# A change to a kernel

A Trainium2 kernel in Tile for eight cores. Each change is traced through the code before it is run; then its result is given, and at the end why.

## The inputs

From the reference program:

~~~python
kernel_name = 'mk_flamingo_gated_d1_seqx_r4_dae9aa'
~~~

The reference program's inputs, by name, type and shape, before any split over the cores:

~~~text
x: bfloat16 [64, 128, 256]
ctx_1024: bfloat16 [64, 128, 256]
mask_BxSxS2_ff1: bfloat16 [64, 128, 128]
g_xattn: bfloat16 [1]
g_ffn: bfloat16 [1]
L0_xattn_Wq: bfloat16 [256, 256]
L0_xattn_bq: bfloat16 [256]
L0_xattn_Wk: bfloat16 [256, 256]
L0_xattn_bk: bfloat16 [256]
L0_xattn_Wv: bfloat16 [256, 256]
L0_xattn_bv: bfloat16 [256]
L0_xattn_Wo: bfloat16 [256, 256]
L0_xattn_bo: bfloat16 [256]
L0_ffn_gate_w: bfloat16 [8, 256]
L0_ffn_w_gate: bfloat16 [8, 1024, 256]
L0_ffn_w_up: bfloat16 [8, 1024, 256]
L0_ffn_w_down: bfloat16 [8, 256, 1024]
~~~

## The kernel

This version passes the check below.

~~~python
import numpy as np
from concourse import mybir
from concourse.replica_groups import get_cc_xor_peer_info
F32 = mybir.dt.float32
BF = mybir.dt.bfloat16
AF = mybir.ActivationFunctionType
OP = mybir.AluOpType
AX = mybir.AxisListType
ALL8 = ("core_a", "core_b", "hbm")
NB = 8
GB = 4
NG = 2
E = 8
K = 32
def input_shard_spec():
    return {
        "x": (ALL8, None, None),
        "ctx_1024": (ALL8, None, None),
        "mask_BxSxS2_ff1": (ALL8, None, None),
        "L0_ffn_w_gate": (ALL8, None, None),
        "L0_ffn_w_up": (ALL8, None, None),
        "L0_ffn_w_down": (ALL8, None, None),
    }
def _consts():
    c = np.zeros((128, 256), np.float32)
    c[:, 0:128] = np.eye(128)
    p = np.arange(128)
    c[:, 128] = 0.25 * ((p // 16) % 2 == 0)
    c[:, 129] = 0.25 * ((p // 16) % 2 == 1)
    c[:, 130:162] = np.arange(1, 33)[None, :]
    return c
class Plan:
    WIRE = 0.16
    def __init__(self, slots):
        self.slots = dict(slots)
        self.tasks = {}
    def add(self, name, where, deps, fn, acq=(), rel=(), at=0.0):
        self.tasks[name] = dict(name=name, where=where, deps=list(deps), fn=fn, acq=acq, rel=rel, at=at, n=len(self.tasks))
    def order(self):
        T = self.tasks
        outs = {n: [] for n in T}
        for n, t in T.items():
            for d in t["deps"]:
                outs[d].append(n)
        rank = {}
        for n in sorted(T, key=lambda n: -T[n]["n"]):
            stack = [n]
            while stack:
                m = stack[-1]
                todo = [o for o in outs[m] if o not in rank]
                if todo:
                    stack += todo
                    continue
                stack.pop()
                rank[m] = min(T[m]["where"].values()) + max([rank[o] + self.WIRE for o in outs[m]], default=0.0)
        free, done, now, left = {}, {}, 0.0, set(T)
        slots, busy = dict(self.slots), []
        seq = []
        while left:
            for f in sorted(b for b in busy if b[0] <= now):
                busy.remove(f)
                for tag in f[1]:
                    slots[tag] += 1
            ready = []
            for n in left:
                t = T[n]
                if t["at"] <= now and all(d in done and done[d] + self.WIRE <= now for d in t["deps"]):
                    ready.append(n)
            ready.sort(key=lambda n: (-rank[n], T[n]["n"]))
            for n in ready:
                t = T[n]
                need = {}
                for tag in t["acq"]:
                    need[tag] = need.get(tag, 0) + 1
                if any(slots[tag] < c for tag, c in need.items()):
                    continue
                best = None
                for e, d in t["where"].items():
                    if free.get(e, 0.0) <= now and (best is None or d < best[1]):
                        best = (e, d)
                if best is None:
                    continue
                e, d = best
                for tag, c in need.items():
                    slots[tag] -= c
                free[e] = done[n] = now + d
                busy.append((now + d + self.WIRE, t["rel"]))
                left.discard(n)
                seq.append((now, e, n))
            now = round(now + 0.02, 4)
            assert now < 1000.0, sorted(left, key=lambda n: T[n]["n"])[:20]
        return [(e, n) for _, e, n in seq], seq
def kernel(tc, ins, outs):
    nc = tc.nc
    PE, DVE, ACT, POOL, SP = nc.tensor, nc.vector, nc.scalar, nc.gpsimd, nc.sync
    groups = [list(range(8))]
    x_in, ctx_in, mask_in = ins["x"], ins["ctx_1024"], ins["mask_BxSxS2_ff1"]
    out = outs[0]
    table = nc.inline_tensor(_consts(), name="ktable")
    with (
        tc.sbuf_pool(name="big", bufs=1) as big,
        tc.sbuf_pool(name="work", bufs=2) as wk,
        tc.psum_pool(name="psA", bufs=4) as psA,
        tc.psum_pool(name="psB", bufs=1) as psB,
    ):
        def t(shape, dt, name):
            return big.tile(shape, dt, name=name)
        early_cm = tc.sbuf_pool(name="early", bufs=1)
        early = early_cm.__enter__()
        def te(shape, dt, name):
            return early.tile(shape, dt, name=name)
        wnat = te([128, 3, 8, 256], BF, "wnat")
        xs = te([128, NB, 256], BF, "xs")
        xnT, cT, qEO, kT = {}, {}, {}, {}
        wT = te([128, 4, 2, 256], BF, "wT")
        cs = te([128, NB, 256], BF, "cs")
        mb = te([128, NB, 128], BF, "mb")
        cst = t([128, 256], F32, "cst")
        wproj = te([128, 4, 2, 256], BF, "wproj")
        gw = te([8, 256], BF, "gw")
        bqk = t([128, 2, 2], BF, "bqk")
        bvT = t([128, 2], BF, "bvT")
        bo_b = te([128, 256], BF, "bo_b")
        gg = t([128, 2], BF, "gg")
        def wload(eng, i):
            nm = ("Wq", "Wk", "Wv", "Wo")[i]
            eng.dma_start(out=wproj[:, i], in_=ins["L0_xattn_" + nm][:, :].rearrange("(n p) d -> p n d", p=128))
        def bload(eng, dst, src, g):
            eng.dma_start(out=dst[:, g * GB:(g + 1) * GB], in_=src[g * GB:(g + 1) * GB].rearrange("b p d -> p b d"))
        def eload(eng, w):
            if w < 2:
                eng.dma_start(out=wnat[:, w], in_=ins[("L0_ffn_w_gate", "L0_ffn_w_up")[w]][0].rearrange("(n p) d -> p n d", p=128))
            else:
                eng.dma_start(out=wnat[:, 2].rearrange("p (a n) d -> p a (n d)", a=2),
                              in_=ins["L0_ffn_w_down"][0].rearrange("(a p) i -> p a i", p=128))
        bload(SP, xs, x_in, 0)
        ACT.dma_start(out=cst[:], in_=table[:, :])
        wload(SP, 1)
        bload(ACT, cs, ctx_in, 0)
        with nc.allow_non_contiguous_dma(reason="small bias columns"):
            SP.dma_start(out=bqk[:, 1], in_=ins["L0_xattn_bk"][:].rearrange("(c p) -> p c", p=128))
            SP.dma_start(out=bqk[:, 0], in_=ins["L0_xattn_bq"][:].rearrange("(c p) -> p c", p=128))
            wload(SP, 0)
            wload(SP, 2)
            SP.dma_start(out=gg[:, 0:1], in_=ins["g_xattn"][:].partition_broadcast(128))
            SP.dma_start(out=gg[:, 1:2], in_=ins["g_ffn"][:].partition_broadcast(128))
            SP.dma_start(out=bvT[:], in_=ins["L0_xattn_bv"][:].rearrange("(c p) -> p c", p=128))
        eload(SP, 0)
        bload(SP, mb, mask_in, 0)
        eload(SP, 1)
        wload(SP, 3)
        SP.dma_start(out=bo_b[:], in_=ins["L0_xattn_bo"][:].partition_broadcast(128))
        bload(SP, xs, x_in, 1)
        bload(SP, cs, ctx_in, 1)
        bload(SP, mb, mask_in, 1)
        eload(SP, 2)
        SP.dma_start(out=gw[:], in_=ins["L0_ffn_gate_w"][:, :])
        order = tc.manual_schedule(engines={mybir.EngineType.DVE, mybir.EngineType.Activation, mybir.EngineType.PE, mybir.EngineType.Pool})
        order.__enter__()
        ident = t([128, 128], BF, "ident")
        identf = cst[:, 0:128]
        sE, sO = cst[:, 128:129], cst[:, 129:130]
        iota = cst[:, 130:162]
        ph = t([128, 8], F32, "ph")
        DVE.memset(ph[:], -0.5)
        euler = t([128, GB, 8], F32, "euler")
        DVE.memset(euler[:], float(np.exp(1.0)))
        va = te([128, NB, 16, 17], BF, "va")
        POOL.memset(va[:, :, :, 16:17], 1.0)
        warm = t([128, 1], F32, "warm")
        ACT.activation(warm[:], ph[:, 0:1], AF.Exp)
        tg = t([128, 2], F32, "tg")
        bqk_f = t([128, 2, 2], F32, "bqk_f")
        bqE = t([128, 2], F32, "bqE")
        bqO = t([128, 2], F32, "bqO")
        xb = t([128, NB, 256], F32, "xb")
        x1 = xb
        brow = te([128, 256], F32, "brow")
        wall = [t([128, 8, 2048], BF, f"wall{i}") for i in range(3)]
        xinT = [t([128, 2, E, GB * K], BF, f"xinT{g}") for g in range(NG)]
        GT = [t([128, E, 128], BF, f"GT{g}") for g in range(NG)]
        gwT = t([128, 2, 8], BF, "gwT")
        rden = t([128, NB, 16], F32, "rden")
        xn2 = [wk.tile([128, GB, 256], BF, name=f"xn2_{g}", bufs=1) for g in range(NG)]
        xe = wk.tile([128, E, 256], BF, name="xe", bufs=1)
        L = {}
        wown = {}
        plan = Plan({"tr": 2, "mm": 2, "S": 4, "pt": 2, "at": 2, "aT": 1, "sg": 2, "hT": 2})
        def task(name, where, deps, fn, acq=(), rel=(), at=0.0):
            plan.add(name, where, deps, fn, acq, rel, at)
        def trps():
            return psB.tile([128, 1024], BF, name="tr", tag="tr", bufs=2)
        def mmps():
            return psB.tile([128, 512], F32, name="mm", tag="mm", bufs=2)
        def copy(e, dst, src):
            if e == "D":
                DVE.tensor_copy(dst, src)
            else:
                ACT.copy(dst, src)
        def pair(ap):
            return ap.rearrange("p (a b) -> p a b", a=2)
        for name, at in dict(x0=3.3, cst=3.0, W1=4.2, c0=5.0, bqk=5.4, W0=5.7, W2=6.1, gg=6.4, bv=6.8, e0=8.9, mb0=9.7, e1=11.2,
                             W3=11.6, bo=11.8, x1=12.6, c1=13.4, mb1=14.1, e2=15.7, gw=15.8).items():
            task(name, {"load": 0.0}, [], None, at=at)
        task("ident", {"D": 0.14}, ["cst"], lambda e: DVE.tensor_copy(ident[:], cst[:, 0:128]))
        def f(e):
            DVE.tensor_copy(bqk_f[:], bqk[:])
            DVE.tensor_scalar(bqE[:], bqk_f[:, 0], sE, None, OP.mult)
            DVE.tensor_scalar(bqO[:], bqk_f[:, 0], sO, None, OP.mult)
        task("bias", {"D": 0.45}, ["bqk", "cst"], f)
        task("tanh", {"A": 0.1}, ["gg"], lambda e: ACT.activation(tg[:], gg[:], AF.Tanh))
        for w in (1, 0, 2, 3):
            def f(e, w=w):
                L["wp", w] = p = trps()
                for dk in range(2):
                    for ot in range(2):
                        PE.transpose(p[:, (dk * 2 + ot) * 128:(dk * 2 + ot + 1) * 128], wproj[:, w, ot, dk * 128:(dk + 1) * 128], ident[:])
            task(f"wt{w}", {"P": 0.3}, ["ident", f"W{w}"], f, acq=("tr",))
            def f(e, w=w):
                src = pair(L.pop(("wp", w))[:, 0:512])
                if w < 3:
                    copy(e, wT[:, w], src)
                else:
                    DVE.tensor_scalar(wT[:, 3], src, tg[:, 0:1], None, OP.mult)
            task(f"w{w}", {"D": 0.34, "A": 0.49} if w < 3 else {"D": 0.4}, [f"wt{w}"] + (["tanh"] if w == 3 else []), f, rel=("tr",))
        for g in range(NG):
            def f(e, g=g):
                L["mv", g] = mv = wk.tile([128, GB, 2], F32, name="mv1")
                sts = [wk.tile([128, 6], F32, name=f"st1{bl}", bufs=1) for bl in range(GB)]
                for bl in range(GB):
                    DVE.bn_stats(sts[bl][:], xs[:, g * GB + bl])
                for bl in range(GB):
                    DVE.bn_aggr(mv[:, bl], sts[bl][:])
                L["ve", g] = ve = wk.tile([128, GB], F32, name="ve1")
                DVE.tensor_scalar(ve[:], mv[:, :, 1], 1e-5, None, OP.add)
            task(f"ln{g}", {"D": 1.95}, [f"x{g}"], f)
            def f(e, g=g):
                L["rs", g] = rs = wk.tile([128, GB], F32, name="rs1")
                POOL.tensor_tensor(rs[:], L.pop(("ve", g))[:], ph[:, 0:GB], OP.pow)
            task(f"lp{g}", {"G": 1.0}, [f"ln{g}"], f)
            def f(e, g=g):
                L["xn", g] = xn = early.tile([128, GB, 256], BF, name="xn1", tag="xn1", bufs=1)
                mv, rs = L.pop(("mv", g)), L.pop(("rs", g))
                for bl in range(GB):
                    DVE.tensor_scalar(xn[:, bl], xs[:, g * GB + bl], mv[:, bl, 0:1], rs[:, bl:bl + 1], OP.subtract, OP.mult)
            task(f"la{g}", {"D": 1.03}, [f"lp{g}"] + (["xt0"] if g else []), f)
            for which, dep, store in (("c", f"c{g}", cT), ("x", f"la{g}", xnT)):
                def f(e, g=g, which=which):
                    src = cs[:, g * GB:(g + 1) * GB] if which == "c" else L.pop(("xn", g))[:]
                    L["t" + which, g] = p = trps()
                    for dk in range(2):
                        for bl in range(GB):
                            PE.transpose(p[:, dk * 512 + bl * 128: dk * 512 + (bl + 1) * 128], src[:, bl, dk * 128:(dk + 1) * 128], ident[:])
                task(f"{which}t{g}", {"P": 0.55}, [dep, "ident"], f, acq=("tr",))
                def f(e, g=g, which=which, store=store):
                    store[g] = early.tile([128, 2, 512], BF, name=which + "T", tag=which + "T", bufs=1)
                    copy(e, store[g][:], pair(L.pop(("t" + which, g))[:]))
                old = {"c": ["k0,0p", "k0,1p", "v0,0p", "v0,1p"], "x": ["q0,0p", "q0,1p"]}[which] if g else []
                task(f"{which}T{g}", {"D": 0.6, "A": 0.9}, [f"{which}t{g}"] + old, f, rel=("tr",))
            for c in range(2):
                def f(e, g=g, c=c):
                    L["k", g, c] = p = mmps()
                    for dk in range(2):
                        PE.matmul(p[:], lhsT=wT[:, 1, dk, c * 128:(c + 1) * 128], rhs=cT[g][:, dk], start=dk == 0, stop=dk == 1)
                task(f"k{g},{c}p", {"P": 0.5}, [f"cT{g}", "w1"], f, acq=("mm",))
                def f(e, g=g, c=c):
                    if g not in kT:
                        kT[g] = early.tile([128, 2, 512], BF, name=f"kT{g}", tag=("kT", "wproj")[g], bufs=1)
                    p = L.pop(("k", g, c))
                    if e == "A":
                        ACT.activation(kT[g][:, c], p[:], AF.Identity, bias=bqk_f[:, 1, c:c + 1])
                    else:
                        DVE.tensor_scalar(kT[g][:, c], p[:], bqk_f[:, 1, c:c + 1], None, OP.add)
                task(f"k{g},{c}", {"A": 0.57, "D": 0.62}, [f"k{g},{c}p", "bias"] + (["wt3"] if g else []), f, rel=("mm",))
                def f(e, g=g, c=c):
                    L["q", g, c] = p = mmps()
                    for dk in range(2):
                        PE.matmul(p[:], lhsT=wT[:, 0, dk, c * 128:(c + 1) * 128], rhs=xnT[g][:, dk], start=dk == 0, stop=dk == 1)
                task(f"q{g},{c}p", {"P": 0.5}, [f"xT{g}", "w0"], f, acq=("mm",))
                for par in range(2):
                    def f(e, g=g, c=c, par=par):
                        if g not in qEO:
                            qEO[g] = early.tile([128, 2, GB, 2, 128], BF, name=f"qEO{g}", tag=("qEO", "cs")[g], bufs=1)
                        pv = L["q", g, c][:].rearrange("p (b q) -> p b q", b=GB)
                        sc, bi = ((sE, bqE), (sO, bqO))[par]
                        if e == "A":
                            ACT.activation(qEO[g][:, c, :, par], pv, AF.Identity, bias=bi[:, c:c + 1], scale=sc)
                        else:
                            DVE.tensor_scalar(qEO[g][:, c, :, par], pv, sc, bi[:, c:c + 1], OP.mult, OP.add)
                    deps = [f"q{g},{c}p", "bias"] + (["ct1"] if g else []) + ([f"q{g},{c},0"] if par else [])
                    task(f"q{g},{c},{par}", {"A": 0.67, "D": 0.72}, deps, f, rel=("mm",) if par else ())
            for h in range(2):
                def f(e, g=g, h=h):
                    L["v", g, h] = p = mmps()
                    for bb in range(2):
                        bl = h * 2 + bb
                        for dk in range(2):
                            PE.matmul(p[:, bb * 256:(bb + 1) * 256], lhsT=cT[g][:, dk, bl * 128:(bl + 1) * 128], rhs=wT[:, 2, dk], start=dk == 0, stop=dk == 1)
                task(f"v{g},{h}p", {"P": 0.52}, [f"cT{g}", "w2"], f, acq=("mm",))
                def f(e, g=g, h=h):
                    b = g * GB + h * 2
                    copy(e, va[:, b:b + 2, :, 0:16], L.pop(("v", g, h))[:].rearrange("p (b h d) -> p b h d", b=2, h=16))
                task(f"v{g},{h}", {"D": 0.6, "A": 0.66}, [f"v{g},{h}p"], f, rel=("mm",))
            def f(e, g=g):
                POOL.tensor_scalar(mb[:, g * GB:(g + 1) * GB], mb[:, g * GB:(g + 1) * GB], 1e9, -1e9, OP.mult, OP.add)
            task(f"mask{g}", {"G": 0.6}, [f"mb{g}"], f)
        def f(e):
            L["brow"] = pb = mmps()
            for dk in range(2):
                PE.matmul(pb[:, 0:256], lhsT=bvT[:, dk:dk + 1].to_broadcast([128, 128]), rhs=wT[:, 3, dk], start=dk == 0, stop=dk == 1)
        task("browp", {"P": 0.3}, ["bv", "w3"], f, acq=("mm",))
        task("brow", {"D": 0.4}, ["browp", "bo", "tanh"],
             lambda e: DVE.scalar_tensor_tensor(brow[:], bo_b[:], tg[:, 0:1], L.pop("brow")[:, 0:256], OP.mult, OP.add), rel=("mm",))
        for b in range(NB):
            task(f"xb{b}", {"G": 0.63}, ["brow", f"x{b // GB}"], lambda e, b=b: POOL.tensor_tensor(xb[:, b], xs[:, b], brow[:], OP.add))
        def f(e):
            L["gw"] = p = trps()
            for dk in range(2):
                PE.transpose(p[:, dk * 8:(dk + 1) * 8], gw[:, dk * 128:(dk + 1) * 128], ident[0:8, 0:8])
        task("gwt", {"P": 0.1}, ["gw", "ident"], f, acq=("tr",))
        task("gwT", {"D": 0.1, "A": 0.1}, ["gwt"], lambda e: copy(e, gwT[:], pair(L.pop("gw")[:, 0:16])), rel=("tr",))
        col = tc.collective(replica_groups=groups, shared_outs=[w[:] for w in wall], sems=3)
        cc = col.__enter__()
        for w in range(3):
            for h in range(2):
                def f(e, w=w, h=h):
                    L["e", w, h] = p = trps()
                    for i in range(8):
                        if w < 2:
                            src = wnat[:, w, i, h * 128:(h + 1) * 128]
                        else:
                            ik = h * 4 + i // 2
                            src = wnat[:, 2].rearrange("p (a n) d -> p a (n d)", a=2)[:, i % 2, ik * 128:(ik + 1) * 128]
                        PE.transpose(p[:, i * 128:(i + 1) * 128], src, ident[:])
                task(f"et{w},{h}", {"P": 0.55}, [f"e{w}", "ident"], f, acq=("tr",))
                def f(e, w=w, h=h):
                    if w not in wown:
                        wown[w] = early.tile([128, 2048], BF, name="wown", tag="wown", bufs=2)
                    copy(e, wown[w][:, h * 1024:(h + 1) * 1024], L.pop(("e", w, h))[:])
                task(f"ew{w},{h}", {"D": 0.6, "A": 0.9}, [f"et{w},{h}"] + (["ag0", "ew1,0", "ew1,1"] if w == 2 else []), f, rel=("tr",))
            def f(e, w=w):
                L["inc", w] = cc.remote_dma_broadcast_einops(wall[w][:], wown[w][:], remote_sem=cc.sems[w], repeat="R p c -> S p R c")
            task(f"share{w}", {"G": 0.1}, [f"ew{w},0", f"ew{w},1"] + ([f"share{w - 1}"] if w else []), f)
            task(f"ag{w}", {"bulk": 11.65}, [f"share{w}", "e2"], None)
            task(f"wall{w}", {"load%d" % w: 2.0}, [f"ag{w}"], None)
        for b in range(NB):
            g, bl = b // GB, b % GB
            for j in range(4):
                def f(e, b=b, j=j):
                    L["S", b, j] = S = psA.tile([128, 512], F32, name="S", tag="S")
                    PE.matmul(S[:], lhsT=mb[:, b], rhs=ident[:].unsqueeze(1).to_broadcast([128, 4, 128]), start=True, stop=False)
                prev = [f"m{b},{j - 1}"] if j else ([f"s{b - 1}"] if b else [])
                need = [f"mask{g}", "ident"] + ([] if j else [f"k{g},0", f"k{g},1", f"q{g},0,1", f"q{g},1,1"])
                task(f"m{b},{j}", {"P": 0.265}, need + prev, f, acq=("S",))
            def f(e, b=b, g=g, bl=bl):
                for c in range(2):
                    for j in range(4):
                        r = slice(32 * j, 32 * j + 32)
                        PE.matmul(L["S", b, j][:, c * 256:(c + 1) * 256], lhsT=kT[g][r, c, bl * 128:(bl + 1) * 128], rhs=qEO[g][r, c, bl], start=False, stop=c == 1)
            task(f"s{b}", {"P": 0.5}, [f"m{b},3"], f)
            for j in range(4):
                def f(e, b=b, j=j):
                    if j == 0:
                        if b < 6:
                            L["pt", b] = early.tile([128, 4, 512], BF, name="pt", tag="pt", bufs=2)
                        else:
                            if b == 6:
                                L["ptx"] = early.tile([128, 3, 4, 512], BF, name="ptx", tag="wnat", bufs=1)
                            L["pt", b] = L["ptx"][:, b - 6]
                    ACT.activation(L["pt", b][:, j], L.pop(("S", b, j))[:], AF.Exp)
                task(f"p{b},{j}", {"A": 0.48}, [f"s{b}"] + ([f"p{b},{j - 1}"] if j else []) + (["et2,0", "et2,1"] if b > 5 else []), f,
                     acq=("pt",) if j == 0 and b < 6 else (), rel=("S",))
            def f(e, b=b):
                pt = L.pop(("pt", b))
                L["o", b] = o = psB.tile([128, 16, 32], F32, name="mm", tag="mm", bufs=2)
                for j in range(4):
                    for c in range(2):
                        for par in range(2):
                            h = 8 * c + 2 * j + par
                            PE.matmul(o[:, h, 0:17], lhsT=pt[:, j, c * 256 + par * 128: c * 256 + (par + 1) * 128], rhs=va[:, b, h], start=True, stop=True)
            task(f"o{b}", {"P": 0.45}, [f"p{b},{j}" for j in range(4)] + [f"v{g},{bl // 2}"], f, acq=("mm",), rel=("pt",) if b < 6 else ())
            def f(e, b=b):
                o = L.pop(("o", b))
                DVE.reciprocal(rden[:, b], o[:, :, 16])
                L["at", b] = at = wk.tile([128, 16, 16], BF, name="at")
                DVE.tensor_tensor(at[:], o[:, :, 0:16], rden[:, b].unsqueeze(2).to_broadcast([128, 16, 16]), OP.mult)
            task(f"a{b}", {"D": 0.63}, [f"o{b}"], f, acq=("at",), rel=("mm",))
            def f(e, b=b):
                at = L.pop(("at", b))
                L["ta", b] = p = trps()
                for dk in range(2):
                    PE.transpose(p[:, dk * 128:(dk + 1) * 128], at[:].rearrange("p h d -> p (h d)")[:, dk * 128:(dk + 1) * 128], ident[:])
            task(f"ta{b}", {"P": 0.14}, [f"a{b}"], f, acq=("tr",), rel=("at",))
            def f(e, b=b):
                L["aT", b] = aT = wk.tile([128, 2, 128], BF, name="aT", bufs=1)
                copy(e, aT[:], pair(L.pop(("ta", b))[:, 0:256]))
            task(f"aT{b}", {"D": 0.2, "A": 0.3}, [f"ta{b}"], f, acq=("aT",), rel=("tr",))
            def f(e, b=b):
                aT = L.pop(("aT", b))
                L["y", b] = p = mmps()
                for dk in range(2):
                    PE.matmul(p[:, 0:256], lhsT=aT[:, dk], rhs=wT[:, 3, dk], start=dk == 0, stop=dk == 1)
            task(f"y{b}", {"P": 0.27}, [f"aT{b}", "w3"], f, acq=("mm",), rel=("aT",))
            task(f"r{b}", {"D": 0.34}, [f"y{b}", f"xb{b}"],
                 lambda e, b=b: DVE.tensor_tensor(x1[:, b], L.pop(("y", b))[:, 0:256], xb[:, b], OP.add), rel=("mm",))
            def f(e, b=b):
                st = wk.tile([128, 6], F32, name="st2")
                DVE.bn_stats(st[:], x1[:, b])
                L["mv2", b] = mv = wk.tile([128, 2], F32, name="mv2", bufs=4)
                DVE.bn_aggr(mv[:], st[:])
                L["ve2", b] = ve = wk.tile([128, 1], F32, name="ve2", bufs=4)
                DVE.tensor_scalar(ve[:], mv[:, 1:2], 1e-5, None, OP.add)
            task(f"ls{b}", {"D": 0.75}, [f"r{b}"], f)
            def f(e, b=b):
                L["rs2", b] = rs = wk.tile([128, 1], F32, name="rs2", bufs=4)
                POOL.tensor_tensor(rs[:], L.pop(("ve2", b))[:], ph[:, 0:1], OP.pow)
            task(f"lq{b}", {"G": 0.51}, [f"ls{b}"], f)
            task(f"lb{b}", {"D": 0.34}, [f"lq{b}"],
                 lambda e, b=b, g=g, bl=bl: DVE.tensor_scalar(xn2[g][:, bl], x1[:, b], L.pop(("mv2", b))[:, 0:1], L.pop(("rs2", b))[:], OP.subtract, OP.mult))
            def f(e, b=b, g=g, bl=bl):
                L["tn", b] = p = trps()
                for dk in range(2):
                    PE.transpose(p[:, dk * 128:(dk + 1) * 128], xn2[g][:, bl, dk * 128:(dk + 1) * 128], ident[:])
            task(f"tn{b}", {"P": 0.14}, [f"lb{b}"], f, acq=("tr",))
            def f(e, b=b, g=g, bl=bl):
                if ("x2T", g) not in L:
                    L["x2T", g] = wk.tile([128, 2, GB, 128], BF, name="x2T", bufs=1)
                copy(e, L["x2T", g][:, :, bl], pair(L.pop(("tn", b))[:, 0:256]))
            task(f"xT2{b}", {"D": 0.2, "A": 0.3}, [f"tn{b}"] + (["lg0"] if g else []), f, rel=("tr",))
        for g in range(NG):
            def f(e, g=g):
                L["lg", g] = pl = mmps()
                for bl in range(GB):
                    for dk in range(2):
                        PE.matmul(pl[:, bl * 8:(bl + 1) * 8], lhsT=L["x2T", g][:, dk, bl], rhs=gwT[:, dk], start=dk == 0, stop=dk == 1)
            task(f"lg{g}", {"P": 0.25}, [f"xT2{g * GB + i}" for i in range(GB)] + ["gwT"], f, acq=("mm",))
            def f(e, g=g):
                lg = L.pop(("lg", g))[:, 0:GB * 8].rearrange("p (b e) -> p b e", b=GB)
                mx = wk.tile([128, GB], F32, name="mx")
                DVE.tensor_reduce(mx[:], lg, AX.X, OP.max)
                L["df", g] = df = wk.tile([128, GB, 8], F32, name="df", bufs=1)
                DVE.tensor_tensor(df[:], lg, mx[:].unsqueeze(2).to_broadcast([128, GB, 8]), OP.subtract)
            task(f"ra{g}", {"D": 0.35}, [f"lg{g}"], f, rel=("mm",))
            def f(e, g=g):
                L["ex", g] = ex = wk.tile([128, GB, 8], F32, name="ex", bufs=1)
                df = L.pop(("df", g))
                if g == 0:
                    ACT.activation(ex[:], df[:], AF.Exp)
                else:
                    POOL.tensor_tensor(ex[:], euler[:], df[:], OP.pow)
            task(f"rb{g}", {"A": 0.12} if g == 0 else {"G": 4.6}, [f"ra{g}"], f)
            def f(e, g=g):
                ex = L.pop(("ex", g))
                sm = wk.tile([128, GB], F32, name="sm")
                DVE.tensor_reduce(sm[:], ex[:], AX.X, OP.add)
                rsm = wk.tile([128, GB], F32, name="rsm")
                DVE.reciprocal(rsm[:], sm[:])
                L["af", g] = af = wk.tile([128, GB, 8], F32, name="af", bufs=1)
                DVE.tensor_tensor(af[:], ex[:], rsm[:].unsqueeze(2).to_broadcast([128, GB, 8]), OP.mult)
            task(f"rc{g}", {"D": 0.56}, [f"rb{g}"], f)
            def f(e, g=g):
                L["afg", g] = afg = wk.tile([128, GB * 8], BF, name="afg")
                POOL.tensor_scalar(afg[:], L["af", g][:].rearrange("p b e -> p (b e)"), tg[:, 1:2], None, OP.mult)
            task(f"rg{g}", {"G": 0.34}, [f"rc{g}", "tanh"], f)
            def f(e, g=g):
                L["pa", g] = pa = mmps()
                PE.transpose(pa[0:32, 0:128], L["af", g][:].rearrange("p b e -> p (b e)"), identf)
            task(f"rd{g}", {"P": 0.2}, [f"rc{g}"], f, acq=("mm",))
            def f(e, g=g):
                L["w0", g] = w0 = wk.tile([32, 128], F32, name="w0", bufs=1)
                DVE.tensor_copy(w0[:], L.pop(("pa", g))[0:32, 0:128])
            task(f"re{g}", {"D": 0.2}, [f"rd{g}"], f, rel=("mm",))
            for r in range(4):
                def f(e, g=g, r=r):
                    w0 = L["w0", g]
                    m8 = wk.tile([32, 8], F32, name="m8")
                    DVE.max(m8[:], w0[:])
                    DVE.match_replace(w0[:], m8[:], w0[:], -1.0)
                task(f"rk{g},{r}", {"D": 0.53}, [f"rk{g},{r - 1}" if r else f"re{g}"], f)
            def f(e, g=g):
                w0 = L.pop(("w0", g))
                sel = wk.tile([32, 128], F32, name="sel", bufs=1)
                DVE.tensor_scalar(sel[:], w0[:], 0.0, None, OP.is_lt)
                cum = wk.tile([32, 128], F32, name="cum", bufs=1)
                DVE.tensor_tensor_scan(cum[:], cst[0:32, 130:131].to_broadcast([32, 128]), sel[:], 0.0, OP.mult, OP.add)
                L["pm", g] = pm = wk.tile([32, 128], F32, name="pm", bufs=1)
                DVE.tensor_tensor(pm[:], cum[:], sel[:], OP.mult)
            task(f"rl{g}", {"D": 0.9}, [f"rk{g},3"], f)
            def f(e, g=g):
                L["pp", g] = pp = mmps()
                PE.transpose(pp[:, 0:32], L.pop(("pm", g))[:], identf[0:32, 0:32])
            task(f"rm{g}", {"P": 0.15}, [f"rl{g}"], f, acq=("mm",))
            def f(e, g=g):
                L["pos", g] = pos = wk.tile([128, GB, E], F32, name="pos", bufs=1)
                DVE.tensor_copy(pos[:], L.pop(("pp", g))[:, 0:32].rearrange("p (b e) -> p b e", b=GB))
            task(f"rn{g}", {"D": 0.1}, [f"rm{g}"], f, rel=("mm",))
            for bl in range(GB):
                def f(e, g=g, bl=bl):
                    if bl == 0:
                        L["P", g] = wk.tile([128, GB, E, K], BF, name="P", bufs=1)
                    DVE.tensor_tensor(L["P", g][:, bl], iota.unsqueeze(1).to_broadcast([128, E, K]), L["pos", g][:, bl].unsqueeze(2).to_broadcast([128, E, K]), OP.is_equal)
                old = [f"gt0,{i}" for i in range(GB)] + [f"ga0,{i}" for i in range(GB)] if g and bl == 0 else []
                task(f"P{g},{bl}", {"D": 0.34}, [f"P{g},{bl - 1}" if bl else f"rn{g}"] + old, f)
                def f(e, g=g, bl=bl):
                    if bl == 0:
                        L["Gt", g] = wk.tile([128, E, GB, K], BF, name="Gt", bufs=1)
                    POOL.tensor_tensor(L["Gt", g][:, :, bl], L["P", g][:, bl], L["afg", g][:, bl * 8:(bl + 1) * 8].unsqueeze(2).to_broadcast([128, E, K]), OP.mult)
                task(f"gt{g},{bl}", {"G": 0.58}, [f"P{g},{bl}", f"rg{g}"] + ([f"gt{g},{bl - 1}"] if bl else []) + (["gT0p"] if g else []), f)
                def f(e, g=g, bl=bl):
                    L["px", g, bl] = px = mmps()
                    for dk in range(2):
                        PE.matmul(px[:, dk * 256:(dk + 1) * 256], lhsT=xn2[g][:, bl, dk * 128:(dk + 1) * 128], rhs=L["P", g][:, bl].rearrange("p e k -> p (e k)"), start=True, stop=True)
                task(f"ga{g},{bl}", {"P": 0.3}, [f"P{g},{bl}", f"lb{g * GB + bl}"], f, acq=("mm",))
                task(f"ge{g},{bl}", {"D": 0.6, "A": 0.49}, [f"ga{g},{bl}"],
                     lambda e, g=g, bl=bl: copy(e, xinT[g][:, :, :, bl * K:(bl + 1) * K], L.pop(("px", g, bl))[:].rearrange("p (a e k) -> p a e k", a=2, e=E)), rel=("mm",))
            def f(e, g=g):
                L["gT", g] = p = trps()
                for ex in range(E):
                    PE.transpose(p[:, ex * 128:(ex + 1) * 128], L["Gt", g][:, ex].rearrange("p b k -> p (b k)"), ident[:])
            task(f"gT{g}p", {"P": 0.55}, [f"gt{g},{i}" for i in range(GB)], f, acq=("tr",))
            task(f"gT{g}", {"D": 0.6, "A": 0.9}, [f"gT{g}p"], lambda e, g=g: copy(e, GT[g][:], L.pop(("gT", g))[:].rearrange("p (e t) -> p e t", e=E)), rel=("tr",))
        def f(e):
            for w in range(3):
                cc.wait_inc(cc.sems[w], L["inc", w], acquire=[wall[w][:]])
            col.__exit__(None, None, None)
        task("gathered", {"none": 0.0}, ["share2"], f)
        for k in range(2 * E):
            g, ex = divmod(k, E)
            for ig in range(2):
                def f(e, k=k, g=g, ex=ex, ig=ig):
                    if ig == 0:
                        L["hT", k] = wk.tile([128, 8, 128], BF, name="hT", bufs=2)
                    pg = psA.tile([128, 4, 128], F32, name="S", tag="S")
                    pu = psA.tile([128, 4, 128], F32, name="S", tag="S")
                    L["gu", k, ig] = pg, pu
                    for w, pw in ((0, pg), (1, pu)):
                        for i4 in range(4):
                            it = ig * 4 + i4
                            for dk in range(2):
                                PE.matmul(pw[:, i4], lhsT=wall[w][:, ex, dk * 1024 + it * 128: dk * 1024 + (it + 1) * 128], rhs=xinT[g][:, dk, ex], start=dk == 0, stop=dk == 1)
                deps = [f"gu{k},0"] if ig else [f"gu{k - 1},1"] if k else ["gathered", "wall0", "wall1"]
                if ex == 0 and ig == 0:
                    deps += [f"ge{g},{i}" for i in range(GB)]
                task(f"gu{k},{ig}", {"P": 1.06}, deps, f, acq=("S", "S") + (("hT",) if ig == 0 else ()))
                def f(e, k=k, ig=ig):
                    L["sg", k, ig] = sg = wk.tile([128, 4, 128], BF, name="sg", bufs=2)
                    ACT.activation(sg[:], L["gu", k, ig][0][:], AF.Silu)
                task(f"si{k},{ig}", {"A": 0.48}, [f"gu{k},{ig}"] + ([f"p{NB - 1},3", "rb0"] if k == 0 and ig == 0 else []) + ([f"si{k - 1 + ig},{1 - ig}"] if k or ig else []), f, acq=("sg",), rel=("S",))
                def f(e, k=k, ig=ig):
                    _, pu = L.pop(("gu", k, ig))
                    DVE.tensor_tensor(L["hT", k][:, ig * 4:(ig + 1) * 4], L.pop(("sg", k, ig))[:], pu[:], OP.mult)
                task(f"mu{k},{ig}", {"D": 0.61}, [f"si{k},{ig}"], f, rel=("S", "sg"))
            def f(e, k=k, ex=ex):
                hT = L.pop(("hT", k))
                L["pd", k] = pd = mmps()
                for ik in range(8):
                    PE.matmul(pd[:, 0:256], lhsT=hT[:, ik], rhs=wall[2][:, ex, ik * 256:(ik + 1) * 256], start=ik == 0, stop=ik == 7)
            task(f"dn{k}", {"P": 1.06}, [f"mu{k},0", f"mu{k},1"] + ([f"dn{k - 1}"] if k else ["wall2"]), f, acq=("mm",), rel=("hT",))
            task(f"xe{k}", {"A": 0.33, "D": 0.34}, [f"dn{k}"] + (["sc0"] if g else []),
                 lambda e, k=k, ex=ex: copy(e, xe[:, ex], L.pop(("pd", k))[:, 0:256]), rel=("mm",))
        def f(e):
            early_cm.__exit__(None, None, None)
            L["late"] = tc.sbuf_pool(name="late", bufs=1, reuse_waits="tile")
            L["pool"] = L["late"].__enter__()
            L["gath"] = L["pool"].tile([128, 8, NB, 256], BF, name="gath")
            L["gcol"] = tc.collective(replica_groups=groups, shared_outs=[L["gath"][:]], sems=NG + 1)
            L["gc"] = L["gcol"].__enter__()
        task("late", {"none": 0.0}, [f"r{b}" for b in range(NB)] + ["gathered", "gwT"] + [f"xe{k}" for k in range(E - 1)], f)
        for g in range(NG):
            def f(e, g=g):
                L["so", g] = so = [psB.tile([128, 512], F32, name=n, tag=n, bufs=2) for n in ("mm", "tr", "mm", "tr")]
                for ex in range(E):
                    for bl in range(GB):
                        r = slice(32 * bl, 32 * bl + 32)
                        PE.matmul(so[bl][:, 0:256], lhsT=GT[g][r, ex], rhs=xe[r, ex], start=ex == 0, stop=ex == 7)
            task(f"sc{g}", {"P": 1.45}, ["late", f"gT{g}"] + [f"xe{g * E + k}" for k in range(E)], f, acq=("mm", "mm", "tr", "tr"))
            for bl in range(GB):
                def f(e, g=g, bl=bl):
                    if bl == 0:
                        L["ob", g] = L["pool"].tile([128, GB, 256], BF, name=f"ob{g}")
                    DVE.tensor_tensor(L["ob", g][:, bl], L["so", g][bl][:, 0:256], x1[:, g * GB + bl], OP.add)
                task(f"ob{g},{bl}", {"D": 0.34}, [f"sc{g}", f"r{g * GB + bl}"] + ([f"ob{g},{bl - 1}"] if bl else []), f, rel=(("mm", "tr")[bl % 2],))
            def f(e, g=g):
                gc, gath, ob = L["gc"], L["gath"], L["ob", g]
                parts = [(0, 4, 0)] if g == 0 else [(0, 2, 1), (2, 4, 2)]
                for arm in tc.SwitchCoreId([mybir.EngineType.Pool, mybir.EngineType.SP]):
                    r = arm.logical % 8
                    for lo, hi, sem in parts:
                        b0, b1 = g * GB + lo, g * GB + hi
                        if r:
                            peer = get_cc_xor_peer_info(arm.logical % 128, r, node_id_4=arm.node_id_4)
                            gc.remote_dma(gath[:, r, b0:b1], ob[:, lo:hi], remote_sem=gc.sems[sem], pid=peer.peer_pid,
                                          routing_id=peer.peer_routing_id, dma_engine_mask=peer.peer_dma_mask)
                        else:
                            if lo == 0:
                                gc.wait_entry_barrier(synchronizes=[gath[:]])
                            n = 0
                            for s in range(1, 8):
                                q = get_cc_xor_peer_info((arm.logical % 128) ^ s, s, node_id_4=arm.node_id_4)
                                n += bin(q.peer_dma_mask).count("1")
                            gc.wait_inc(gc.sems[sem], n, acquire=[gath[:, :, b0:b1]])
                            for s in range(8):
                                src = ob[:, lo:hi] if s == 0 else gath[:, s, b0:b1]
                                SP.dma_start(out=out[s * NB + b0: s * NB + b1].rearrange("b p d -> p b d"), in_=src)
            task(f"send{g}", {"G": 0.5}, [f"ob{g},{bl}" for bl in range(GB)], f)
        sequence, _ = plan.order()
        for e, n in sequence:
            if plan.tasks[n]["fn"] is not None:
                plan.tasks[n]["fn"](e)
        L["gcol"].__exit__(None, None, None)
        L["late"].__exit__(None, None, None)
        order.__exit__(None, None, None)
~~~

## The check

Each version is built for the chip and then run in the instruction-level simulator with its race detector on. The run must end, and the outputs must be finite and agree with the reference within bounds. A version can fail by a data race, a semaphore race, a deadlock, NaN or inf, wrong values, a read of memory that it has not written, or a refusal by the build. The simulator fills memory that was never written with NaN and refuses most reads of bytes that still belong to an earlier tile. Tile gives a tile its slot at its first write; tiles of one tag take their slots in the order in which the code first writes them, while other ready work may be reordered; a deadlock over slots is found when the kernel is built.

## Change 1, to the kernel above

~~~diff
--- before.py
+++ after.py
@@ -3,6 +3,7 @@
 from concourse.replica_groups import get_cc_xor_peer_info
 F32 = mybir.dt.float32
 BF = mybir.dt.bfloat16
+I32 = mybir.dt.int32
 AF = mybir.ActivationFunctionType
 OP = mybir.AluOpType
 AX = mybir.AxisListType
@@ -427,13 +428,91 @@
                     L["x2T", g] = wk.tile([128, 2, GB, 128], BF, name="x2T", bufs=1)
                 copy(e, L["x2T", g][:, :, bl], pair(L.pop(("tn", b))[:, 0:256]))
             task(f"xT2{b}", {"D": 0.2, "A": 0.3}, [f"tn{b}"] + (["lg0"] if g else []), f, rel=("tr",))
+        onesf = t([128, 1], F32, "onesf")
+        DVE.memset(onesf[:], 1.0)
+        flag = t([1, 2], I32, "flag")
+        def redo(g):
+            bufs = wk.tile([128, GB, E, K], BF, name="P", bufs=1)
+            pe = bufs[:].rearrange("p b e k -> p (b e k)").rearrange("p (two n) -> p two n", two=2)
+            bufs = wk.tile([128, E, GB, K], BF, name="Gt", bufs=1)
+            sides = bufs[:].rearrange("p e b k -> p (e b k)")
+            at = sides[:, 0:256].rearrange("p (h d) -> p h d", h=16)
+            aT = pair(sides[:, 256:512])
+            m4 = wk.tile([128, 4], F32, name="g_m", bufs=1)
+            rd = wk.tile([128, 4], F32, name="g_r", bufs=1)
+            st = wk.tile([128, 6], F32, name="g_st", bufs=1)
+            mv = wk.tile([128, 2], F32, name="g_mv", bufs=1)
+            ve = wk.tile([128, 1], F32, name="g_ve", bufs=1)
+            def bank(dt):
+                return psB.tile([128, 512 if dt == F32 else 1024], dt, name="tr", tag="tr", bufs=2)
+            for bl in range(GB):
+                b = g * GB + bl
+                for j in range(4):
+                    r = slice(32 * j, 32 * j + 32)
+                    S = bank(F32)
+                    for i, (c, par) in enumerate(((0, 0), (0, 1), (1, 0), (1, 1))):
+                        PE.matmul(S[:, i * 128:(i + 1) * 128], lhsT=ident[:], rhs=mb[:, b], start=True, stop=False)
+                        PE.matmul(S[:, i * 128:(i + 1) * 128], lhsT=qEO[g][r, c, bl, par], rhs=kT[g][r, c, bl * 128:(bl + 1) * 128], start=False, stop=True)
+                    DVE.tensor_reduce(m4[:], S[:].rearrange("p (i k) -> p i k", i=4), AX.X, OP.max)
+                    DVE.tensor_scalar(m4[:], m4[:], -1.0, None, OP.mult)
+                    for i in range(4):
+                        ACT.activation(pe[:, 0, i * 128:(i + 1) * 128], S[:, i * 128:(i + 1) * 128], AF.Exp, bias=m4[:, i:i + 1])
+                    pT = bank(BF)
+                    for i in range(4):
+                        PE.transpose(pT[:, i * 128:(i + 1) * 128], pe[:, 0, i * 128:(i + 1) * 128], ident[:])
+                    DVE.tensor_copy(pe[:, 1], pT[:, 0:512])
+                    o = bank(F32)
+                    for i, (c, par) in enumerate(((0, 0), (0, 1), (1, 0), (1, 1))):
+                        PE.matmul(o[:, i * 32:i * 32 + 17], lhsT=pe[:, 1, i * 128:(i + 1) * 128], rhs=va[:, b, 8 * c + 2 * j + par], start=True, stop=True)
+                    ov = o[:, 0:128].rearrange("p (i d) -> p i d", i=4)
+                    DVE.reciprocal(rd[:], ov[:, :, 16])
+                    for i, (c, par) in enumerate(((0, 0), (0, 1), (1, 0), (1, 1))):
+                        DVE.tensor_scalar(at[:, 8 * c + 2 * j + par], ov[:, i, 0:16], rd[:, i:i + 1], None, OP.mult)
+                p = bank(BF)
+                for dk in range(2):
+                    PE.transpose(p[:, dk * 128:(dk + 1) * 128], sides[:, dk * 128:(dk + 1) * 128], ident[:])
+                DVE.tensor_copy(aT, pair(p[:, 0:256]))
+                p = bank(F32)
+                for dk in range(2):
+                    PE.matmul(p[:, 0:256], lhsT=aT[:, dk], rhs=wT[:, 3, dk], start=dk == 0, stop=dk == 1)
+                DVE.tensor_tensor(x1[:, b], p[:, 0:256], xs[:, b], OP.add)
+                DVE.tensor_tensor(x1[:, b], x1[:, b], brow[:], OP.add)
+                DVE.bn_stats(st[:], x1[:, b])
+                DVE.bn_aggr(mv[:], st[:])
+                DVE.tensor_scalar(ve[:], mv[:, 1:2], 1e-5, None, OP.add)
+                POOL.tensor_tensor(ve[:], ve[:], ph[:, 0:1], OP.pow)
+                DVE.tensor_scalar(xn2[g][:, bl], x1[:, b], mv[:, 0:1], ve[:], OP.subtract, OP.mult)
+                p = bank(BF)
+                for dk in range(2):
+                    PE.transpose(p[:, dk * 128:(dk + 1) * 128], xn2[g][:, bl, dk * 128:(dk + 1) * 128], ident[:])
+                DVE.tensor_copy(L["x2T", g][:, :, bl], pair(p[:, 0:256]))
+        for g in range(NG):
+            def f(e, g=g):
+                r = rden[:, g * GB:(g + 1) * GB].rearrange("p b h -> p (b h)")
+                lo = wk.tile([128, GB * 16], F32, name="lo", bufs=1)
+                DVE.tensor_scalar(lo[:], r, 1e-20, None, OP.is_ge)
+                L["cnt", g] = cnt = wk.tile([128, 1], F32, name="cnt")
+                DVE.scalar_tensor_tensor(lo[:], r, 1e20, lo[:], OP.is_le, OP.mult, accum_out=cnt[:])
+            task(f"fa{g}", {"D": 0.4}, [f"a{g * GB + i}" for i in range(GB)], f)
+            def f(e, g=g):
+                L["fl", g] = p = mmps()
+                PE.matmul(p[0:1, 0:1], lhsT=L.pop(("cnt", g))[:], rhs=onesf[:], start=True, stop=True)
+            task(f"fb{g}", {"P": 0.15}, [f"fa{g}"], f, acq=("mm",))
+            task(f"fc{g}", {"D": 0.1}, [f"fb{g}"], lambda e, g=g: DVE.tensor_copy(flag[:, g:g + 1], L.pop(("fl", g))[0:1, 0:1]), rel=("mm",))
+            def f(e, g=g):
+                good = nc.values_load(flag[0:1, g:g + 1], engines=(mybir.EngineType.PE, mybir.EngineType.DVE, mybir.EngineType.Activation, mybir.EngineType.Pool),
+                                      min_val=0, max_val=128 * 64)
+                with tc.If(good != 128 * 64, preferred_fallthrough_block=False):
+                    redo(g)
+            task(f"if{g}", {"none": 0.0}, [f"fc{g}"] + [f"xT2{g * GB + i}" for i in range(GB)] + (["gT0p"] + [f"ga0,{i}" for i in range(GB)] if g else []), f,
+                 acq=("tr", "tr"), rel=("tr", "tr"))
         for g in range(NG):
             def f(e, g=g):
                 L["lg", g] = pl = mmps()
                 for bl in range(GB):
                     for dk in range(2):
                         PE.matmul(pl[:, bl * 8:(bl + 1) * 8], lhsT=L["x2T", g][:, dk, bl], rhs=gwT[:, dk], start=dk == 0, stop=dk == 1)
-            task(f"lg{g}", {"P": 0.25}, [f"xT2{g * GB + i}" for i in range(GB)] + ["gwT"], f, acq=("mm",))
+            task(f"lg{g}", {"P": 0.25}, [f"if{g}", "gwT"], f, acq=("mm",))
             def f(e, g=g):
                 lg = L.pop(("lg", g))[:, 0:GB * 8].rearrange("p (b e) -> p b e", b=GB)
                 mx = wk.tile([128, GB], F32, name="mx")
~~~

### Trace

1. Hunks in order.
- `I32` names a dtype.
- `onesf` ([128,1] F32) and `flag` ([1,2] I32) are new tiles in `big`; `onesf` gets a DVE memset.
- `redo(g)` recomputes attention for one group. It takes `wk` tags `P` and `Gt`, new `wk` tags `g_m`, `g_r`, `g_st`, `g_mv`, `g_ve`, and PSUM tag `tr`. It rewrites `x1`, `xn2[g]` and `L["x2T", g]`.
- `fa`, `fb`, `fc` count sane reciprocals into `flag`, with new `wk` tags `lo` and `cnt`.
- `if{g}` loads the count into registers of four engines and guards `redo`.
- `lg{g}` now depends on `if{g}`.

2. Count. `rden[:, g*4:(g+1)*4]` flattens to [128,64], written by `a0..a3` or `a4..a7`, which are all deps of `fa`. `lo` becomes 0 or 1; the second op multiplies `(r <= 1e20)` by `lo` and sums into `cnt`. The maximum is 64 per partition. `fb` contracts 128 partitions with `onesf`: 64*128 = 8192 = `128 * 64`, exact in fp32. `p[0:1, 0:1]` is written before `fc` reads it. `fc` converts to int32 in SBUF. A softmax denominator in a normal range gives 8192, so the branch is not taken. Accumulation is F32, so no low-precision objection arises.

3. Is any tile read in `redo(0)` already replaced? `qEO[0]` has tag `qEO` and `kT[0]` tag `kT`; group 1 uses `cs` and `wproj`. `va`, `mb`, `xs`, `wT`, `brow` have one slot and one tile each. `ptx` replaces `wnat`, which `redo` does not read. All are live.

4. Can `late` exit `early` before `redo(1)` is emitted? `late` lists `r{b}`, `gathered`, `gwT`, `xe0..xe6`, not `if1`. `xe0` follows `dn0`, which needs `wall2`. In the plan, `ag0`, `ag1`, `ag2` share the single resource `bulk`, 11.65 each, starting after 15.7, so `wall2` ends near 53. `if1` follows `xT2` of blocks 4..7, plus `ga0` and `gT0p`. Attention costs about 1.92 of ACT per block, but the four `S` slots make the blocks follow each other about 3.65 apart, about 29 for eight, so `if1` likely falls below 53. The emission order puts `if1` first, although no dependency states it.

5. Slots with `bufs=1`. `redo(0)` writes `P` and `Gt`, then `P0,0` and `gt0,0` allocate them again; the earlier tiles have no later reader. `redo(1)` needs group 0's tiles finished: `ga0,*` are deps for `P`, `gT0p` for `Gt`, and `gT0p` follows every `gt0,*`, the other reader of `P`. Afterwards `P1,0` waits on `rn1`, which follows `lg1` and `if1`. No cycle. The two `tr` slots are acquired in the plan, and every earlier `tr` tile has its reader emitted. `m4`, `rd`, `st`, `mv`, `ve` are each allocated once per call.

6. `redo`, bl=0, j=0: bank S is [128,512] F32 = 2048 bytes, one bank. For i=0, `ident` as lhsT against `mb` gives out[q,k] = mb[q,k]; the original `lhsT=mb[:, b]` gave [k,q], so this is the intended transpose. The second matmul contracts 32 rows of `qEO` and `kT`, both at `32*j`. For i=1, `start=True` clears the whole bank's bits, but i=0's group is complete, which the Trainium skill's PSUM page makes harmless. Middle j=2: rows 64..95, heads 8c+4+par. Last j=3: rows 96..127, heads up to 15. The pairs fill 16 heads. `pe[:, 0]` and `pe[:, 1]` are 512 elements each of `P`'s 1024. `sides[:, 0:512]` lies inside `Gt`'s 1024, and all of `at` is written by j=3 before the transpose. The final `x1` is y + xs + brow, the same sum as through `xb`.

7. Operand rules: in `redo` POOL touches only `ve` and `ph`, both SBUF. Bias `m4[:, i:i+1]` is a [128,1] pointer. Transposes from BF go to a BF tile. `tensor_tensor` takes one PSUM input at most. No illegal operand appears.

8. Space. The pools hold near 208 KiB, so bytes per partition are summed, each tile padded to 32.
- `big` before: cst 1024; bqk, bvT, gg 96; ident 256; ph 32; euler 128; warm, tg 64; bqk_f, bqE, bqO 96; xb 8192; wall 98304; xinT 8192; GT 4096; gwT 32; rden 512. Total 121024.
- `early`: wnat 12288; xs 4096; wT 4096; cs 4096; mb 2048; wproj 4096; gw and bo_b 1024; va 4352; brow 1024; wown 8192; xn1, cT, xT, kT 8192; qEO 4096; pt 8192. Total 65792.
- `wk` before: xn2 4096; xe 4096; mv1, ve1, rs1 192; st1 128; at 1024; aT 512; st2 64; mv2, ve2, rs2 384; x2T 2048; mx, sm, rsm 192; df, ex, af 384; afg 128; w0 512; m8 64; sel, cum, pm 1536; pos 128; P and Gt 4096; hT 4096; sg 2048. Total 25728.

Before: 212544.

9. Limit: the Trainium skill's SBUF page gives 224 KiB active less 16 KiB of descriptor scratch, 208 KiB = 212992 bytes. The passing version leaves 448.

10. Additions: `onesf` 32, `flag` 32 (a one-partition tile still takes its bytes everywhere), five `g_*` tiles 160, `lo` 64*4 = 256, `cnt` with default `bufs=2` 64. Sum 544. New total 213088, over by 96. Does reuse rescue it? `P` and `Gt` reuse old tags and cost nothing, but the seven new `wk` tags have slots of their own. `late` (36864) is smaller than `early`, so the peak lies while `early` is open, when `fa`, `flag` and `redo` are all live. Without padding the sum would be about 212160 and would fit; the stated padding is 32 bytes, so it does not.

11. Branch mechanics: the `If` covers PE, DVE, ACT and POOL, the same four engines as `values_load`. How it behaves inside the open `tc.collective` is not decided by the printed lines.

12. Weighing: the dataflow, banks, slots and values close. The padded space sum exceeds 208 KiB by 96 bytes, on every schedule, and would be met at build before anything runs. The margin is thin and rests on the exact padding and limit. The forecast is a build refusal for lack of SBUF; if the sum is slightly high, the version should pass.

Verdict before the run: the build refuses it (chance of passing: 42 in 100).

### Result

The version was refused by the build.

~~~text
ValueError: Not enough space for pool "early" with 64.25 kb per partition, max_allocated=0 in MemoryType.SB. There was 64 kb per partition left
Pool allocated at kernel.py:129
~~~

## Trying a fix

Steps 8 to 10 of the trace found this fault. The message's 64.25 kb is step 8's 65792 bytes for `early`; the 64 kb left, read exactly, means 256 bytes missing where step 10 computed 96, so likely 160 more bytes were unavailable or lost to rounding. Regaining step 10's whole 544 covers either reading.

~~~diff
--- before.py
+++ after.py
@@ -24,5 +24,5 @@
     }
 def _consts():
-    c = np.zeros((128, 256), np.float32)
+    c = np.zeros((128, 162), np.float32)
     c[:, 0:128] = np.eye(128)
     p = np.arange(128)
@@ -117,5 +117,5 @@
         cs = te([128, NB, 256], BF, "cs")
         mb = te([128, NB, 128], BF, "mb")
-        cst = t([128, 256], F32, "cst")
+        cst = t([128, 162], F32, "cst")
         wproj = te([128, 4, 2, 256], BF, "wproj")
         gw = te([8, 256], BF, "gw")
@@ -490,5 +490,5 @@
             def f(e, g=g):
                 r = rden[:, g * GB:(g + 1) * GB].rearrange("p b h -> p (b h)")
-                lo = wk.tile([128, GB * 16], F32, name="lo", bufs=1)
+                lo = wk.tile([128, GB * 16], F32, name="lo", tag="sel", bufs=1)
                 DVE.tensor_scalar(lo[:], r, 1e-20, None, OP.is_ge)
                 L["cnt", g] = cnt = wk.tile([128, 1], F32, name="cnt")
~~~

Columns 162 to 255 of `cst` are never read: 1024 bytes become 672, saving 352. `lo` fits in the 512-byte slot of `sel` and saves 256; each tile of that tag is written and last read on DVE inside one task, so the sharing cannot deadlock. The 608 saved exceed the 544 added, leaving less in use than in the passing version. The main risk is a second fault in the `If` inside the open collective, which the refusal hid. Chance of passing: 75 in 100.

The patched version passed the check.

The run confirms that the space fault is gone, and that the `If` passes where the plan emits it; the patched version was not run on a chip. The risk named in the try was misplaced: by the plan's durations `gathered` closes `col` before `if0` is emitted, and `gcol` opens only in `late`, so no collective is open around either `If`. The patch cures the fault and keeps the whole change. `lo` and `sel` lose separate slots, which adds a wait between uses already on DVE. `onesf` could also go, since `cst[:, 130:131]` already holds 1.0.

## Why change 1 failed

The deciding rules are one set of slots per tag and padding of each tile to 32 bytes, both from the description of Tile; the shortage itself comes from the build. The new tags of `big` and `work` take their space beside `early`, on every schedule. Before the change those two pools left `early` just enough room, and `P` and `Gt` in `redo` stay free of cost because they reuse existing tags.

On a chip. The build refuses this version, so no program exists and nothing reaches a chip.

The trace in hindsight. The forecast was right, and by the right cause. Steps 8 to 10 decided it: the `early` total and the 544 added bytes both stand on recount.

False if the message's 64 kb is exact: step 10, "over by 96", repeated in step 12, where the message gives 65792 - 65536 = 256; and step 9, "leaves 448", where it would be 544 - 256 = 288. The trace's tile sums recount unchanged, so the other 160 bytes lie in an unprinted reserve or in rounding.

Step 9's limit was taken from the Trainium skill's SBUF page, not from the builder. Step 11 is false where it puts the `If` inside the open `tc.collective`. `ag0` starts after `e2` at 15.7 and takes 11.65, so `share2` and then `gathered`, which calls `col.__exit__`, come near 29. The four `S` slots make the blocks follow each other about 3.65 apart, so `p3,3` ends no earlier than about 26.3, and the chain to `xT23` puts `if0` no earlier than about 32. The patched version keeps both `If` blocks and passes, but it does not test an `If` inside an open collective.

To carry over. When a change adds small tiles to a kernel whose pools already reach within a few hundred bytes of the SBUF limit, sum every tag padded to 32 bytes times its `bufs`, and check which new tiles take a tag of their own instead of an existing one.
